# A change to a kernel

A Trainium2 kernel in raw Bass. Each change is traced through the code before it is run; then its result is given, and at the end why.

## The inputs

From the reference program:

~~~python
kernel_name = 'mk_gnn_resnorm_d2_gnn_r8_46cb7a'
~~~

The reference program's inputs, by name, type and shape:

~~~text
x: float32 [6250, 256]
src: int32 [106250]
dst: int32 [106250]
L0_gnn_hyperedge_attr: float32 [1250, 256]
L0_gnn_W: float32 [256, 256]
L0_gnn_att: float32 [1, 8, 64]
L1_gnn_W_gc: float32 [256, 256]
L1_gnn_b_gc: float32 [256]
L1_gnn_W_res: float32 [256, 256]
L1_gnn_b_res: float32 [256]
L1_gnn_Wg: float32 [256, 64]
L1_gnn_bg: float32 [64]
L1_gnn_w1: float32 [64, 256, 512]
L1_gnn_b1: float32 [64, 512]
L1_gnn_w2: float32 [64, 512, 256]
L1_gnn_b2: float32 [64, 256]
L1_gnn_gamma: float32 [256]
L1_gnn_beta: float32 [256]
~~~

## The kernel

This version passes the check below. Parts that the changes do not touch are left out, as marked.

~~~python
from contextlib import ExitStack
import concourse.bass as bass
from concourse import mybir
F32 = mybir.dt.float32
F16 = mybir.dt.float16
BF16 = mybir.dt.bfloat16
I32 = mybir.dt.int32
I16 = mybir.dt.int16
ALU = mybir.AluOpType
ACT = mybir.ActivationFunctionType
X = mybir.AxisListType.X
P = 128
NODES, FEAT = 6250, 256
NTILE = -(-NODES // P)
LAST = NODES - (NTILE - 1) * P
EDGES = 106250
STEP = 17
EFULL = EDGES // P
EREST = EDGES - P * EFULL
ECOLS = EFULL + 1
ECOL = -(-ECOLS // 2) * 2
PAIR = 2 * P
NT = -(-2 * (EDGES // PAIR + NTILE) // 16) * 16
NTM = 4 * P
HEADS, CH = 8, 32
HYPER = 1250
HC = HYPER + 1
HCH = 10
SKIP = float(1 << 20)
BANK = 512
# ... lines 31 to 33 left out
SLOTS = EXPERTS * CAP
# ... lines 35 to 39 left out
class Order:
    def __init__(self, eng, sem):
        self.eng, self.sem, self.base, self.n = eng, sem, 0, 0
    def on(self, eng):
        self.eng = eng
        return self
# ... lines 46 to 57 left out
        self.sem, self.total = sem, 0
# ... lines 59 to 64 left out
HALVES = 5
EARLY = PER * NTILE
class EdgeScatter:
    def __init__(self, table, slot, pay, done):
        self.table, self.slot, self.pay, self.done = table, slot, pay, done
        self.landed, self.n = [0, 0], 0
    def on(self, pool):
        self.pool, self.bound = pool, pool.to_reg(P * NT - 1)
        return self
    def columns(self, first, last):
        for c in range(first, last):
            g = self.n // STEP % 2
            if self.n % STEP == 0 and self.landed[g]:
                self.pool.wait_ge(self.done[g], self.landed[g])
            self.pool.indirect_dma_start(self.table[:, :], bass.IndirectOffsetOnAxis(ap=self.slot[:, c:c + 1], axis=0),
                                         self.pay[:, c, :], None, bounds_check=self.bound,
                                         oob_is_err=False).then_inc(self.done[g], 16)
            self.landed[g] += 16
            self.n += 1
    def finish(self):
        for u in range(2):
            if self.landed[u]:
                self.pool.wait_ge(self.done[u], self.landed[u])
def banks(base, width):
    return [(c, min(BANK, width - c)) for c in range(0, width, BANK)]
def phase_rank(nc, k):
    with ExitStack() as ctx:
        sb = lambda n, s, d: ctx.enter_context(nc.sbuf_tensor(n, s, d))
        ps = lambda n, s, d: ctx.enter_context(nc.psum_tensor(n, s, d))
        sem = k.sem
        HIGH = 64
        ROWS = HIGH + NTILE
        key = sb("key", [P, 2, ECOL], I32)
        keyi = sb("keyi", [P, 2, ECOL], I32)
# ... lines 99 to 108 left out
        offp = sb("off_parts", [ROWS, ECOL], F16)
        diag = sb("diag", [NTILE, NTILE], F32)
        tiles = sb("tiles", [P, NTILE], F32)
        tilesi = sb("tilesi", [P, NTILE], I32)
        ends = sb("ends", [P, NTILE], F32)
        base = sb("base", [P, ROWS], F32)
        basec = sb("base_column", [ROWS, 1], F32)
        tnum = sb("tnum", [P, 4], F32)
# ... lines 117 to 123 stand in the diff
        s_kset = sem("keys_padded")
# ... lines 125 to 132 stand in the diff
        s_run = sem("totals_scanned")
        s_tot = sem("totals_spread")
# ... lines 135 to 138 left out
        s_cp = sem("bucket_slots_taken")
        s_tabs = sem("tables_ready")
        s_out, stored = k.stores(48)
        block = ctx.enter_context(nc.Block())
        halves = banks(0, ECOL)
        eqa = k.big1[:, :, :].rearrange("p i n -> p (i n)").bitcast(F16)[:, 0:EQA * ECOL].rearrange("p (b t) -> p b t", b=EQA)
        eq = [eqa[:, b, :] if b < EQA else eqb[:, b - EQA, :] for b in range(NTILE)]
        @block.sync
        def _(sp):
            sp.wait_ge(s_kset, 1)
# ... lines 149 to 156 stand in the diff
            sp.wait_ge(s_out, stored)
# ... lines 158 to 164 stand in the diff
                               base=0, pattern=[[1, P]], channel_multiplier=-1).then_inc(s_const, 1)
            o(pool.memset(k.ident[:, :], 0.0))
            pool.affine_select(out=k.ident[:, :], in_=k.ident[:, :], compare_op=ALU.not_equal, fill=1.0,
# ... lines 168 to 172 left out
            o(pool.affine_select(out=sel[:, :, :], in_=sel[:, :, :], compare_op=ALU.not_equal, fill=1.0,
                                 base=0, pattern=[[-1, NTILE], [0, P]], channel_multiplier=1))
            pool.affine_select(out=sel[:, :, :], in_=sel[:, :, :], compare_op=ALU.not_equal, fill=1.0,
# ... lines 176 to 178 left out
            pool.memset(wide1[:, :], 1.0).then_inc(s_const, 1)
            pool.iota(k.iota[:, :], [[1, P]], base=0, channel_multiplier=0,
# ... lines 181 to 187 stand in the diff
            act.activation(upper16[:, :], k.upper[:, :], ACT.Copy).then_inc(s_u16, 1)
        @block.tensor
        def _(pe):
            pe.wait_ge(s_const, 8)
            pe.wait_ge(s_u16, 1)
            for j in range(2):
# ... lines 194 to 204 left out
                for b in range(NTILE):
                    n = j * NTILE + b
                    if n >= 2:
                        pe.wait_ge(s_cp, n - 1)
# ... lines 209 to 214 left out
        def _(dve):
            o = k.order.on(dve)
            dve.memset(key[:, :, :], NTILE * P).then_inc(s_kset, 1)
            o(dve.memset(base[:, :], 0.0))
            dve.wait_ge(s_keys, 64)
            for j in range(2):
                o(dve.tensor_scalar(keyi[:, 1, :], key[:, j, :], 7, None, ALU.arith_shift_right))
                o(dve.tensor_copy(bucket[:, :], keyi[:, 1, :]))
# ... lines 223 to 234 stand in the diff
                dve.sem_inc(s_run, 1)
                dve.wait_ge(s_tot, j + 1)
                o(dve.tensor_scalar(tiles[:, :], pB[:, 0, 0:NTILE], float(PAIR - 1), None, ALU.add))
# ... lines 238 to 240 left out
                o(dve.tensor_scalar(tiles[:, :], tiles[:, :], 1.0, 2.0, ALU.max, ALU.mult))
# ... lines 242 to 254 left out
                o(dve.memset(slotf[:, :, :], float(1 << 24)))
                for b in range(NTILE):
                    n = j * NTILE + b
                    dve.wait_ge(s_v, n + 1)
                    if b >= 2:
# ... lines 260 to 271 stand in the diff
                o(dve.tensor_scalar(tabf[:, 2 - j, :], tabf[:, j, :], float(NTILE - 1), None, ALU.min))
                if j == 0:
# ... lines 274 to 276 left out
def phase_project(nc, k):
    with ExitStack() as ctx:
# ... lines 279 to 284 stand in the diff
        xT = sb("xT", [P, 2, 2, P], F32)
# ... lines 286 to 295 stand in the diff
        s_tr = sem("x_transposed")
# ... lines 297 to 302 stand in the diff
        s_out, stored = k.stores(16)
        idle = k.idle
        block = ctx.enter_context(nc.Block())
# ... lines 306 to 334 stand in the diff
            act.sem_inc(s_cp, 2)
            def project(t, u, dst):
                act.wait_ge(s_tr, t + 1)
                act.activation(xT[:, u, :, :], pT[:, u, :, :], ACT.Copy).then_inc(s_xT, 1)
                act.wait_ge(s_mm, t + 1)
# ... lines 340 to 358 stand in the diff
                for c in range(2):
                    last = pe.transpose(pT[:, u, c, :], xin[:, u, c * P:(c + 1) * P], k.ident[:, :])
                last.then_inc(s_tr, 1)
            def project(t, u):
                pe.wait_ge(s_xT, t + 1)
                pe.sem_inc(s_xfree, 1)
                pe.wait_ge(s_cp, t + 1)
                pe.sem_inc(idle["pe"], 1)
# ... lines 367 to 411 stand in the diff
        snap = sb("snap", [P, 2, HC], F32)
        lc = sb("log_counts", [P, 2, HC], F32)
        none = sb("no_edge", [P, 2, HC], F32)
# ... lines 415 to 421 stand in the diff
        s_mm = sem("counted")
# ... lines 423 to 431 left out
        s_fill = sem("DS_prefilled")
        idle = k.idle
# ... lines 434 to 440 stand in the diff
            sp.wait_ge(s_in, loaded)
            with sp.Fori(0, NT // Q) as i:
                for q in range(Q // 2):
                    bucket = sp.value_load(tab[0:1, bass.ds(i * (Q // 2) + q, 1)], min_val=0, max_val=NTILE)
                    sp.wait_ge(s_evac, bucket + 1)
                    sp.sem_inc(s_go, 1)
        @block.gpsimd
        def _(pool):
            pool.wait_ge(s_z, 7)
            pool.wait_ge(s_fill, 16)
            scatter = k.targets.on(pool)
# ... lines 452 to 470 left out
        def _(dve):
            dve.memset(snap[:, 1, :], 0.0).then_inc(s_z, 1)
            dve.memset(fill[:, :, 0:1], -1.0).then_inc(s_z, 1)
            dve.memset(fill[:, :, 1:2], 0.0).then_inc(s_z, 1)
# ... lines 475 to 478 left out
            dve.wait_ge(s_in, loaded)
            with dve.Fori(0, NT // (U * Q)) as i:
                for u in range(U):
# ... lines 482 to 484 left out
                    for q in range(Q):
                        e = edges[:, bass.ds(n * Q + q, 1), :].rearrange("p a b -> p (a b)")
                        dve.tensor_scalar(ohn[:, u, q, :], k.iota16[:, 0:P], e[:, 0:1], None, ALU.is_equal).then_inc(s_oh, 1)
                        dve.tensor_scalar(ohe[:, u, q, :], k.iota16[:, :], e[:, 1:2], None, ALU.is_equal).then_inc(s_oh, 1)
        @block.tensor
        def _(pe):
# ... lines 491 to 496 left out
            with pe.Fori(0, NT // (U * Q)) as i:
                for u in range(U):
                    n = i * U + u
                    for q in range(Q):
                        pe.wait_ge(s_oh, n * (2 * Q) + 2 * q + 2)
# ... lines 502 to 511 left out
        def _(act):
            act.sem_inc(s_evac, 1)
            act.wait_ge(s_z, 7)
            act.wait_ge(s_in, loaded)
            def snapshot(b, u):
# ... lines 517 to 521 left out
                act.activation(snap[:, u, :], run[:, 0:HC], ACT.Copy, accum_out=k.degrun[:, bass.ds(b, 1)]).then_inc(s_snap, 1)
                act.wait_ge(s_snap, b + 1)
                act.sem_inc(s_evac, 1)
            def logs(b, u, joined):
# ... lines 526 to 538 left out
                act.dma_start(k.LC[bass.ds(b, 1), :, :].rearrange("a p n -> (a p) n"), lc[:, u, :]).then_inc(s_LC[u], 16)
# ... lines 540 to 555 left out
def phase_softmax(nc, k):
    with ExitStack() as ctx:
        sb = lambda n, s, d: ctx.enter_context(nc.sbuf_tensor(n, s, d))
        ps = lambda n, s, d: ctx.enter_context(nc.psum_tensor(n, s, d))
        sem = k.sem
# ... lines 561 to 582 left out
        s_x = sem("leaky_ready")
# ... lines 584 to 591 left out
        idle = k.idle
        block = ctx.enter_context(nc.Block())
        row = lambda t, i: t[:, bass.ds(i, 1), :].rearrange("p a n -> p (a n)")
        @block.sync
        def _(sp):
            sp.dma_start(nb[:, :, :], k.bT[:, 0:HC].partition_broadcast(P)).then_inc(s_b, 16)
            for u in range(2):
                sp.dma_start(lc[:, u, :], k.LC[u, :, :]).then_inc(s_lc[u], 16)
            def load(i, u):
                sp.wait_ge(s_m, i * HEADS + HEADS)
                sp.sem_inc(idle["sp"], 1)
                sp.dma_start(lc[:, u, :], k.LC[bass.ds(i + 2, 1), :, :].rearrange("a p n -> (a p) n")).then_inc(s_lc[u], 16)
            with sp.Fori(0, NTILE // 2 - 1) as i:
                for u in range(2):
                    load(i * 2 + u, u)
            load(NTILE - 3, 0)
        @block.gpsimd
        def _(pool):
            scatter = k.targets.on(pool)
            for h in range(2 * NTILE):
                if h:
                    pool.wait_ge(s_pm, h + 2)
                first = min(EARLY + h * HALVES, ECOLS)
                scatter.columns(first, min(first + HALVES, ECOLS))
            scatter.finish()
        @block.vector
        def _(dve):
# ... lines 619 to 622 left out
            dve.tensor_scalar(a2[:, :, HEADS:], k.a[:, :, :], -0.2, None, ALU.mult).then_inc(s_a2, 1)
            dve.wait_ge(s_b, 16)
            def leaky(i, u, h):
                dve.wait_ge(s_low, i * HEADS + h + 1)
                dve.scalar_tensor_tensor(Pb[:, h, :], nb[:, h, :], ai[:, u, h:h + 1], low[:, h % HALF, :],
                                         ALU.subtract, ALU.min).then_inc(s_x, 1)
            def masked(i, u, h):
                dve.wait_ge(s_x, i * HEADS + h + 1)
# ... lines 631 to 637 left out
            def scale(i, u, g):
# ... lines 639 to 641 left out
                dve.tensor_tensor(xs[:, hs, :], row(k.big1, i)[:, g * HALF * CH:(g + 1) * HALF * CH].rearrange("p (h c) -> p h c", c=CH),
                                  rs[:, u, hs].unsqueeze(2).to_broadcast([P, HALF, CH]), ALU.mult).then_inc(s_xs, 1)
            def half(i, u, g, before, loaded):
# ... lines 645 to 652 left out
                if g == 0:
                    dve.wait_ge(s_lc[u], loaded)
# ... lines 655 to 686 left out
        def _(act):
# ... lines 688 to 691 left out
            def split(i, u):
                act.activation(ai[:, u, :], row(a2, i), ACT.Copy).then_inc(s_ai, 1)
            def lower(i, u, h, used):
                if used is not None:
                    act.wait_ge(s_x, used)
# ... lines 697 to 707 left out
            def keep(i, u):
# ... lines 709 to 711 left out
                act.activation(row(k.rD, i), rs[:, u, :], ACT.Copy).then_inc(s_kept, 1)
# ... lines 713 to 766 left out
def phase_messages_back(nc, k):
    with ExitStack() as ctx:
        sb = lambda n, s, d: ctx.enter_context(nc.sbuf_tensor(n, s, d))
        ps = lambda n, s, d: ctx.enter_context(nc.psum_tensor(n, s, d))
        sem = k.sem
        Q, B = 4, 4
        NI = NT // Q
        ROW = FEAT + HEADS
# ... lines 775 to 781 stand in the diff
        ohT = sb("ohTS", [P, 2, Q, P], BF16)
        u3 = sb("u3", [P, NTILE, 3, 2 * HEADS], BF16)
        rest = sb("u_rest", [P, NTILE, 2 * HEADS], F32)
        uq = sb("uq", [P, 2, Q // 2, 3, 2 * HEADS], BF16)
        rows = sb("rowsS", [P, B, Q, ROW], F32)
        z = sb("zS", [P, Q, HEADS], F32)
        low = sb("lowS", [P, Q, HEADS], F32)
        w = sb("wS", [P, 2, Q, HEADS], F32)
# ... lines 790 to 796 stand in the diff
        s_oe = sem("oe_ready")
# ... lines 798 to 801 left out
        s_oh = sem("source_oh_ready")
# ... lines 803 to 812 left out
        idle = k.idle
        block = ctx.enter_context(nc.Block())
# ... lines 815 to 821 stand in the diff
        @block.gpsimd
        def _(pool):
            bound = pool.to_reg(HCH * P - 1)
            pool.wait_ge(s_tb, 16)
            pool.wait_ge(s_idx, 1)
            for n in range(NI):
                if n >= B:
                    pool.wait_ge(s_mm, (n - B) * (Q // 2) + Q // 2)
                for q in range(Q):
                    pool.indirect_dma_start(rows[:, n % B, q, :], None, k.OEB[:, :],
                                            bass.IndirectOffsetOnAxis(ap=idx[:, n * Q + q:n * Q + q + 1], axis=0),
                                            bounds_check=bound).then_inc(s_g[n % B], 16)
        @block.tensor
        def _(pe):
            pe.wait_ge(s_in, loaded)
# ... lines 837 to 848 left out
            pe.wait_ge(s_oe, HCH // 2 + 1)
            def transpose(n, u):
                pe.wait_ge(s_oh, n + 1)
                pe.wait_ge(s_Tc, n + 1)
                pe.sem_inc(idle["pe"], 1)
                for q in range(Q):
                    last = pe.transpose(pO[:, u % 2, q, :], oh[:, u % B, q, :], k.ident[:, :])
                last.then_inc(s_T, 1)
# ... lines 857 to 893 left out
        def _(act):
            act.wait_ge(s_in, loaded)
# ... lines 896 to 901 left out
            def buckets(n, u):
                at = [act.value_load(tab[0:1, bass.ds(n * (Q // 2) + q, 1)], min_val=0, max_val=NTILE - 1) for q in range(Q // 2)]
                act.wait_ge(s_U, n + 1)
                act.sem_inc(idle["act"], 1)
                for q in range(Q // 2):
                    act.activation(uq[:, u % 2, q, :, :].rearrange("p s n -> p (s n)"),
                                   u3[:, bass.ds(at[q], 1), :, :].rearrange("p a s n -> p (a s n)"), ACT.Copy).then_inc(s_uq, 1)
# ... lines 909 to 935 left out
        def _(dve):
# ... lines 937 to 946 left out
            dve.memset(k.big1[:, :, :], 0.0).then_inc(s_z, 1)
            dve.wait_ge(s_in, loaded)
            dve.tensor_scalar(idx[:, :], edges[:, :, 1], 0.0, None, ALU.max).then_inc(s_idx, 1)
# ... lines 950 to 959 left out
            def prepare(n, u):
                dve.tensor_tensor(oh[:, u % B, :, :], k.iota[:, :].unsqueeze(1).to_broadcast([P, Q, P]),
                                  edges[:, bass.ds(n * Q, Q), 0:1].to_broadcast([P, Q, P]), ALU.is_equal).then_inc(s_oh, 1)
# ... lines 963 to 972 left out
            def weigh(n, u):
                r = rows[:, u % B, :, 0:FEAT].rearrange("p q (h c) -> p q h c", c=CH)
                dve.wait_ge(s_e, n + 1)
                dve.tensor_tensor(r, r, w[:, u % 2, :, :].unsqueeze(3).to_broadcast([P, Q, HEADS, CH]), ALU.mult).then_inc(s_mul, 1)
# ... lines 977 to 989 left out
            def step(n, u, gathered, more):
                at = buckets(n - 1)
# ... lines 992 to 999 left out
            def last(n, u, gathered):
                at = buckets(n - 1)
# ... lines 1002 to 1016 left out
def phase_first_norm(nc, k):
    with ExitStack() as ctx:
        sb = lambda n, s, d: ctx.enter_context(nc.sbuf_tensor(n, s, d))
        ps = lambda n, s, d: ctx.enter_context(nc.psum_tensor(n, s, d))
        sem = k.sem
        K = 7
# ... lines 1023 to 1033 left out
        s_w = sem("W_gc_loaded")
        s_e = sem("target_edges_loaded")
        s_x = [sem("xc_loaded0"), sem("xc_loaded1")]
# ... lines 1037 to 1048 left out
        block = ctx.enter_context(nc.Block())
        rows = lambda t, r, n: t[r * K * P:(r * K + n) * P, :].rearrange("(i p) n -> p i n", p=P)
        @block.sync
        def _(sp):
            def load(r):
# ... lines 1054 to 1057 left out
                sp.dma_start(xc[:, u, 0:full, :], rows(k.x, r, full)).then_inc(s_x[u], 16)
                if full < K:
                    sp.dma_start(xc[0:LAST, u, full, :], k.x[(NTILE - 1) * P:NODES, :]).then_inc(s_x[u], 16)
# ... lines 1061 to 1075 left out
        def _(pool):
            pool.wait_ge(s_e, 32)
            pool.tensor_copy(k.idxT[:, :], k.edgesT[:, :, 1]).then_inc(s_gi, 1)
            pool.memset(k.big2[:, :, :], 0.0).then_inc(s_gi, 1)
# ... lines 1080 to 1166 left out
def phase_gather(nc, k):
    with ExitStack() as ctx:
        sb = lambda n, s, d: ctx.enter_context(nc.sbuf_tensor(n, s, d))
        ps = lambda n, s, d: ctx.enter_context(nc.psum_tensor(n, s, d))
        sem = k.sem
        Q, B = 4, 4
        edges, tab, idx = k.edgesT, k.tabT, k.idxT
        oh = sb("ohT", [P, B, Q, P], F32)
        rows = sb("rows", [P, B, Q, FEAT + 1], F32)
# ... lines 1176 to 1184 left out
        s_w, loaded = k.inputs(48)
        s_m0 = sem("ones_column_set")
        s_oh = sem("oh_ready")
# ... lines 1188 to 1199 left out
        idle = k.idle
        block = ctx.enter_context(nc.Block())
# ... lines 1202 to 1212 left out
                sp.sem_inc(idle["sp"], 1)
# ... lines 1214 to 1221 left out
        def _(pool):
            bound = pool.to_reg(NTILE * P - 1)
            for n in range(NI):
                if n >= B:
                    pool.wait_ge(s_mm, (n - B) * (Q // 2) + Q // 2)
                for q in range(Q):
                    pool.indirect_dma_start(rows[:, n % B, q, 0:FEAT], None, k.H[:, :],
                                            bass.IndirectOffsetOnAxis(ap=idx[:, n * Q + q:n * Q + q + 1], axis=0),
                                            bounds_check=bound).then_inc(s_g[n % B], 16)
# ... lines 1231 to 1312 left out
def phase_route(nc, k):
    with ExitStack() as ctx:
        sb = lambda n, s, d: ctx.enter_context(nc.sbuf_tensor(n, s, d))
        ps = lambda n, s, d: ctx.enter_context(nc.psum_tensor(n, s, d))
        sem = k.sem
        G, E = 7, EXPERTS
# ... lines 1319 to 1331 left out
        first = sb("first", [P, G], F32)
# ... lines 1333 to 1335 left out
        slot = sb("slot", [P, NTILE, 2], F32)
# ... lines 1337 to 1352 left out
        s_w, loaded = k.inputs(32)
# ... lines 1354 to 1372 left out
        block = ctx.enter_context(nc.Block())
# ... lines 1374 to 1409 left out
        def _(pe):
# ... lines 1411 to 1419 left out
            def logits(t):
                r, i = t // G, t % G
                pe.wait_ge(s_x3T, t + 1)
                if i == 0 and r >= 2:
                    pe.wait_ge(s_L, r - 1)
                for c in range(2):
                    last = pe.matmul(pL[:, r % 2, i * E:(i + 1) * E], x3T[:, t % 2, c, :], Wg[:, c, :], start=(c == 0), stop=(c == 1))
                last.then_inc(s_lg, 1)
# ... lines 1428 to 1448 left out
        def _(act):
            act.wait_ge(s_sq, 1)
            act.activation(din[:, :], din[:, :], ACT.Sqrt).then_inc(s_sq, 1)
            for t in range(NTILE):
                act.wait_ge(s_tr3, t + 1)
                if t >= 2:
                    act.wait_ge(s_lg, t - 1)
                act.activation(x3T[:, t % 2, :, :].rearrange("p c n -> p (c n)"), p3[:, t % 2, 0:2 * P], ACT.Copy).then_inc(s_x3T, 1)
            act.wait_ge(s_dv, 1)
            act.activation(k.gate[:, 1, :], v[:, 1, :], ACT.Exp).then_inc(s_ex, 1)
        @block.vector
        def _(dve):
# ... lines 1461 to 1501 left out
            def place(r):
                u = r % 2
                rank = pR[:, u, 0:G * E].rearrange("p (i e) -> p i e", e=E)
                dve.wait_ge(s_pr, r + 1)
                o(dve.tensor_scalar(M[:, :, :], rank, float(CAP), SKIP, ALU.is_ge, ALU.mult))
                o(dve.tensor_tensor(pos[:, :, :], rank, along(ebase[:, :]), ALU.add))
                dve.sem_inc(s_prf, 1)
                o(dve.tensor_tensor(pos[:, :, :], pos[:, :, :], M[:, :, :], ALU.add))
                for j in range(2):
                    o(dve.tensor_tensor(M[:, :, :], A[j][:, r * G:(r + 1) * G, :], pos[:, :, :], ALU.mult))
                    o(dve.tensor_reduce(slot[:, r * G:(r + 1) * G, j], M[:, :, :], X, ALU.add))
                if r == NR - 1:
                    o(dve.tensor_scalar(slot[:, NTILE - 1, :], slot[:, NTILE - 1, :], padskip[:, :], None, ALU.add))
                dve.tensor_copy(sidx[:, r * G:(r + 1) * G, :], slot[:, r * G:(r + 1) * G, :]).then_inc(s_idx, 1)
# ... lines 1516 to 1555 left out
def phase_experts(nc, k):
    with ExitStack() as ctx:
        sb = lambda n, s, d: ctx.enter_context(nc.sbuf_tensor(n, s, d))
        ps = lambda n, s, d: ctx.enter_context(nc.psum_tensor(n, s, d))
        sem = k.sem
# ... lines 1561 to 1578 left out
        s_in, loaded = k.inputs(48)
# ... lines 1580 to 1594 left out
        idle = k.idle
        block = ctx.enter_context(nc.Block())
# ... lines 1597 to 1602 left out
        def _(sp):
# ... lines 1604 to 1610 left out
            def load(t, u, i):
                e = sp.value_load(tab[0:1, bass.ds(t, 1)], min_val=0, max_val=EXPERTS - 1)
                at = sp.value_load(tab[0:1, bass.ds(t + 2 * P, 1)], min_val=0, max_val=SLOTS // P)
                sp.wait_ge(s_y, t + 1)
                sp.sem_inc(idle["sp"], 1)
# ... lines 1616 to 1674 left out
        def _(act):
            act.wait_ge(s_in, loaded)
            act.sem_inc(s_g, 2)
            act.wait_ge(s_b, 1)
            def body(t, u, i):
                e = act.value_load(tab[0:1, bass.ds(t, 1)], min_val=0, max_val=EXPERTS - 1)
                act.wait_ge(s_h, t + 3)
                act.wait_ge(s_y, t + B - 1)
                act.sem_inc(idle["act"], 1)
                for c in range(HK):
                    last = act.activation(hT[:, u % 2, c, :], pH[:, u % 2, c, :], ACT.Gelu, bias=b1T[:, c, bass.ds(e, 1)])
                last.then_inc(s_g, 1)
            tiles(act, body)
        @block.vector
        def _(dve):
            o = k.order.on(dve)
            dve.memset(ones3[:, :], 1.0).then_inc(s_o3, 1)
            dve.wait_ge(s_in, loaded)
# ... lines 1693 to 1701 left out
            def rows(t, u):
# ... lines 1703 to 1720 left out
        def _(pool):
            pool.sem_inc(s_yfree, 2)
            def store(t, u, stored):
                pool.wait_ge(s_yc, t + 3)
                pool.sem_inc(idle["pool"], 1)
                pool.dma_start(k.ybuf[bass.ds(t * P, P), :], y[:, u, :]).then_inc(s_st[u], 16)
                pool.wait_ge(s_st[u], stored)
                pool.sem_inc(s_yfree, 1)
            with pool.Fori(0, MT // 2) as i:
                for u in range(2):
                    store(i * 2 + u, u, i * 16 + 16)
            store(MT - 1, 0, 16 * (MT // 2) + 16)
def phase_last_norm(nc, k):
    with ExitStack() as ctx:
        sb = lambda n, s, d: ctx.enter_context(nc.sbuf_tensor(n, s, d))
        ps = lambda n, s, d: ctx.enter_context(nc.psum_tensor(n, s, d))
        sem = k.sem
        K, B, S = 7, 6, 4
        NR = NTILE // K
        rows = sb("crows", [P, B, 2, FEAT], F32)
# ... lines 1741 to 1752 left out
        s_in, loaded = k.inputs(32)
# ... lines 1754 to 1770 left out
        block = ctx.enter_context(nc.Block())
        @block.sync
        def _(sp):
            sp.dma_start(gb[:, 0, :], k.gamma.partition_broadcast(P)).then_inc(s_in, 16)
            sp.dma_start(gb[:, 1, :], k.beta.partition_broadcast(P)).then_inc(s_in, 16)
            for r in range(NR):
                sp.wait_ge(s_o, (r + 1) * K)
                full = K if r < NR - 1 else K - 1
                sp.dma_start(k.out[r * K * P:(r * K + full) * P, :].rearrange("(i p) n -> p i n", p=P),
                             k.big1[:, r * K:r * K + full, :]).then_inc(s_out, 16)
            sp.dma_start(k.out[(NTILE - 1) * P:NODES, :], k.big1[0:LAST, NTILE - 1, :]).then_inc(s_out, 16)
            sp.wait_ge(s_out, stored)
        @block.gpsimd
        def _(pool):
# ... lines 1785 to 1796 left out
            for r in range(NR):
                x = k.big1[:, r * K:(r + 1) * K, :]
                pool.tensor_tensor(x, x, offset[:, :].unsqueeze(1).to_broadcast([P, K, FEAT]), ALU.add).then_inc(s_xo, 1)
        @block.tensor
        def _(pe):
            for t in range(K):
                pe.wait_ge(s_y, t + 1)
                last = pe.matmul(pc[:, 0, 0:FEAT], k.ones[:, :], k.big2[:, t, 0:FEAT], start=(t == 0), stop=(t == K - 1))
            last.then_inc(s_p, 1)
            for t in range(NTILE):
                last_tile = t == NTILE - 1
                if last_tile:
                    pe.wait_ge(s_mask, 1)
                w = mask if last_tile else k.ones
                pe.wait_ge(s_f, t + 1)
                pe.matmul(pc[:, 1, 0:FEAT], w[:, :], k.big2[:, t, 0:FEAT], start=(t == 0), stop=last_tile)
                pe.wait_ge(s_sq, t + 1)
                pe.matmul(pc[:, 2, 0:FEAT], w[:, :], sq[:, t % S, :], start=(t == 0), stop=last_tile).then_inc(s_sum, 1)
# ... lines 1815 to 1835 left out
        def _(dve):
            o = k.order.on(dve)
            dve.wait_ge(s_in, loaded)
# ... lines 1839 to 1883 left out
            def finish(r):
                sl = slice(r * K, (r + 1) * K)
                dve.wait_ge(s_rd, r + 1)
                o(dve.reciprocal(rstd[:, sl], rstd[:, sl]))
                o(dve.scalar_tensor_tensor(nmr[:, sl], mv[:, sl, 0], -1.0, rstd[:, sl], ALU.mult, ALU.mult))
                dve.sem_inc(s_n, 1)
# ... lines 1890 to 1894 left out
PHASES = [phase_rank, phase_project, phase_count, phase_softmax, phase_messages_back, phase_first_norm, phase_gather, phase_route,
          phase_experts, phase_last_norm]
def gnn_resnorm_kernel(nc, x, src, dst, attr, W, att, W_gc, b_gc, W_res, b_res, Wg, bg, w1, b1, w2, b2, gamma, beta, out):
    with ExitStack() as ctx:
        k = Ctx()
        k.x, k.src, k.dst, k.attr, k.W, k.att, k.out = x, src, dst, attr, W, att, out
        k.W_gc, k.b_gc, k.W_res, k.b_res, k.Wg, k.bg = W_gc, b_gc, W_res, b_res, Wg, bg
        k.w1, k.b1, k.w2, k.b2, k.gamma, k.beta = w1, b1, w2, b2, gamma, beta
        k.sem = lambda n: ctx.enter_context(nc.semaphore(n))
# ... lines 1904 to 1907 left out
        k.idle = {e: k.sem("idle_" + e) for e in ("pool", "act", "pe", "sp", "dve")}
        k.inputs = Shared(k.sem("inputs_loaded"))
        k.stores = Shared(k.sem("stores_landed"))
# ... lines 1911 to 1917 stand in the diff
        k.total = k.dram("total_counts", (P, HC), F32)
        k.OEB = k.dram("hyperedge_rows", (HCH * P, FEAT + HEADS), F32)
        k.H = k.dram("h_table", (NTILE * P, FEAT), F32)
        k.xbuf = k.dram("expert_inputs", (SLOTS + P, FEAT), F32)
        k.ybuf = k.dram("expert_outputs", (MT * P, FEAT), F32)
        k.b2parts = k.dram("output_bias_parts", (EXPERTS, 3, FEAT), BF16)
        k.etab = k.dram("expert_of_tile", (1, 4 * P), I32)
# ... lines 1925 to 1931 left out
        k.bE = sb("bE", [P, HCH, HEADS], F32)
        k.ends = sb("ends_int", [P, NTILE], I32)
# ... lines 1934 to 1936 left out
        k.big1 = sb("big1", [P, NTILE, FEAT], F32)
        lasting, k.sem = k.sem, early_sem
# ... lines 1939 to 1958 stand in the diff
        nc.clear_and_free_semaphores(early)
        nc.all_engine_barrier()
        k.sem = lasting
        k.gate = sb("gate", [P, 2, NTILE], F32)
        k.gidx = sb("gather_slot", [P, NTILE, 2], I32)
        k.big2 = sb("big2", [P, NTILE, FEAT + 1], F32)
        with ExitStack() as targets:
# ... lines 1966 to 1971 left out
        for phase in PHASES[7:]:
# ... lines 1973 to 1991 left out
~~~

## The check

Each version is built for the chip and then run in the instruction-level simulator with its race detector on. The run must end, and the outputs must be finite and agree with the reference within bounds. A version can fail by a data race, a semaphore race, a deadlock, NaN or inf, wrong values, a read of memory that it has not written, or a refusal by the build. The simulator fills memory that was never written with NaN and refuses most reads of bytes that still belong to an earlier tile.

## Change 1, to the kernel above

~~~diff
--- before.py
+++ after.py
@@ -117,7 +117,6 @@
         cmp = sb("cmp", [P, 4, NTILE], F32)
         tabf = sb("tabf", [P, 3, 4], F32)
         tabi = sb("tabi", [P, 3, 4], I32)
-        fill = sb("fill", [P, NT, 2], F32)
         T = ps("column_totals", [P, 2 * BANK], F32)
         V = ps("slots_by_bucket", [P, 2, 2 * BANK], F32)
         pB = ps("bucket_totals", [P, 2, BANK], F32)
@@ -125,8 +124,6 @@
         s_keys = sem("keys_loaded")
         s_const = sem("constants_ready")
         s_pool = sem("pool_order_a")
-        s_fillr = sem("fill_ready")
-        s_fill = sem("slots_prefilled")
         s_u16 = sem("upper16_ready")
         s_eq = sem("bucket_onehots_ready")
         s_T = sem("column_totals_summed")
@@ -149,8 +146,6 @@
             for j, e in enumerate((k.src, k.dst)):
                 sp.dma_start(key[:, j, 0:EFULL], e[0:P * EFULL].rearrange("(p t) -> p t", t=EFULL)).then_inc(s_keys, 16)
                 sp.dma_start(key[0:EREST, j, EFULL:EFULL + 1], e[P * EFULL:EDGES].rearrange("(p t) -> p t", t=1)).then_inc(s_keys, 16)
-            sp.wait_ge(s_fillr, 1)
-            sp.dma_start(k.SS.rearrange("(p t) c -> p t c", p=P), fill[:, :, :]).then_inc(s_fill, 16)
             sp.wait_ge(s_tabs, 1)
             for j in range(3):
                 sp.dma_start(k.tab[j, :].rearrange("(p t) -> p t", p=P), tabi[:, j, :]).then_inc(s_out, 16)
@@ -158,7 +153,6 @@
         @block.gpsimd
         def _(pool):
             o = Order(pool, s_pool)
-            pool.memset(fill[:, :, :], -1.0).then_inc(s_fillr, 1)
             pool.memset(k.ones[:, :], 1.0).then_inc(s_const, 1)
             o(pool.memset(k.upper[:, :], 1.0))
             pool.affine_select(out=k.upper[:, :], in_=k.upper[:, :], compare_op=ALU.is_gt, fill=0.0,
@@ -181,7 +175,6 @@
                       allow_small_or_imprecise_dtypes=True).then_inc(s_const, 1)
             pool.iota(k.iota16[:, :], [[1, HC]], base=0, channel_multiplier=0,
                       allow_small_or_imprecise_dtypes=True).then_inc(s_const, 1)
-            pool.wait_ge(s_fill, 16)
         @block.scalar
         def _(act):
             act.wait_ge(s_const, 8)
@@ -223,12 +216,13 @@
                 for b in range(NTILE):
                     dve.tensor_scalar(eq[b], bucket[:, :], float(b), None, ALU.is_equal).then_inc(s_eq, 1)
                 o(dve.tensor_scalar(keyi[:, 0, :], key[:, j, :], P - 1, None, ALU.bitwise_and))
-                o(dve.tensor_copy(k.pay[:, j, :, 0], keyi[:, 0, :]))
                 if j == 0:
-                    o(dve.tensor_scalar(k.pay[:, 0, :, 1], key[:, 1, :], float(HYPER), None, ALU.min))
+                    o(dve.tensor_scalar(k.pay1[:, :, 0], keyi[:, 0, :], 1.0, None, ALU.add))
+                    o(dve.tensor_scalar(k.pay1[:, :, 1], key[:, 1, :], float(HYPER), 1.0, ALU.min, ALU.add))
                     dve.wait_ge(s_const, 8)
                 else:
-                    o(dve.tensor_copy(k.pay[:, 1, :, 1], key[:, 0, :]))
+                    o(dve.tensor_copy(k.pay[:, :, 0], keyi[:, 0, :]))
+                    o(dve.tensor_copy(k.pay[:, :, 1], key[:, 0, :]))
                 dve.wait_ge(s_T, j + 1)
                 o(dve.tensor_tensor_scan(run[:, :], wide1[:, :], T[0:ROWS, 0:ECOL], 0.0, ALU.mult, ALU.add))
                 o(dve.tensor_scalar(diag[:, :], k.ident[0:NTILE, 0:NTILE], run[0:NTILE, ECOL - 1:ECOL], None, ALU.mult))
@@ -260,12 +254,14 @@
                         dve.wait_ge(s_cp, n - 1)
                     dve.copy_predicated(slotf[:, b % 2, :], eq[b].bitcast(I16), V[:, n % 2, 0:ECOL]).then_inc(s_cp, 1)
                 dve.wait_ge(s_cp, (j + 1) * NTILE)
-                slot = (k.slotS, k.slotD)[j]
                 o(dve.tensor_tensor(slotf[:, 0, :], slotf[:, 0, :], slotf[:, 1, :], ALU.min))
                 o(dve.tensor_scalar(keyi[:, 0, :], slotf[:, 0, :], MIDDLE, None, ALU.add))
                 o(dve.tensor_scalar(keyi[:, 1, :], keyi[:, 0, :], 7, None, ALU.arith_shift_right))
                 o(dve.tensor_scalar(keyi[:, 0, :], keyi[:, 0, :], P - 1, None, ALU.bitwise_and))
-                o(dve.scalar_tensor_tensor(slot[:, :], keyi[:, 0, :], float(NT), keyi[:, 1, :], ALU.mult, ALU.add))
+                if j == 0:
+                    o(dve.tensor_copy(k.place[:, :, :], keyi[:, :, :]))
+                else:
+                    o(dve.scalar_tensor_tensor(k.slotD[:, :], keyi[:, 0, :], float(NT), keyi[:, 1, :], ALU.mult, ALU.add))
                 o(dve.tensor_tensor(cmp[:, :, :], ends[:, :].unsqueeze(1).to_broadcast([P, 4, NTILE]),
                                     tnum[:, :].unsqueeze(2).to_broadcast([P, 4, NTILE]), ALU.is_le))
                 o(dve.tensor_reduce(tabf[:, j, :], cmp[:, :, :], X, ALU.add))
@@ -279,6 +275,10 @@
         sb = lambda n, s, d: ctx.enter_context(nc.sbuf_tensor(n, s, d))
         ps = lambda n, s, d: ctx.enter_context(nc.psum_tensor(n, s, d))
         sem = k.sem
+        RING = 16
+        ROUNDS = ECOL // RING
+        HEAD = ECOL - (NTILE // 2) * 2 * RING
+        HNT = NT // 2
         W = sb("W", [P, 2, FEAT], F32)
         attb = sb("attb", [P, HEADS, 2 * CH], F32)
         xin = sb("xin", [P, 2, FEAT], F32)
@@ -286,10 +286,15 @@
         eh = sb("eh", [P, HCH, FEAT], F32)
         prod = sb("prod", [P, 7 * FEAT], F32)
         bTs = sb("bTs", [HEADS, HCH * P], F32)
+        ohp = sb("onehot_row", [P, RING, 2, P], F16)
+        oht = sb("onehot_tile", [P, RING, NT], F16)
+        pl = ps("placed_sums", [P, 4, BANK], F32)
         pT = ps("pT", [P, 2, 2, P], F32)
         pX = ps("pX", [P, 2, BANK], F32)
         pC = ps("pC", [P, BANK], F32)
+        assert ECOL % RING == 0 and HEAD == 4 * RING and HCH % 2 == 0
         s_w = sem("w_loaded")
+        s_att = sem("att_loaded")
         s_x = [sem("x_loaded0"), sem("x_loaded1")]
         s_xfree = sem("x_free")
         s_xz = sem("x_buffers_zeroed")
@@ -297,6 +302,8 @@
         s_xT = sem("xT_ready")
         s_mm = sem("projected")
         s_cp = sem("projection_copied")
+        s_oh = sem("place_onehots_ready")
+        s_pl = sem("column_placed")
         s_b = sem("b_ready")
         s_bT = sem("bT_ready")
         s_bTs = sem("bT_copied")
@@ -306,29 +313,24 @@
         @block.sync
         def _(sp):
             sp.dma_start(W[:, :, :], k.W.rearrange("(c p) n -> p c n", p=P)).then_inc(s_w, 16)
-            sp.dma_start(attb[:, :, :], k.att[0, :, :].partition_broadcast(P)).then_inc(s_w, 16)
             sp.wait_ge(s_xz, 1)
+            for c in range(HCH):
+                rows = min(P, HYPER - c * P)
+                sp.wait_ge(s_xfree, c + 1)
+                sp.dma_start(xin[0:rows, c % 2, :], k.attr[c * P:c * P + rows, :]).then_inc(s_x[c % 2], 16)
+                if rows < P:
+                    sp.dma_start(xin[rows:rows + 1, c % 2, :], k.attr[HYPER - 1:HYPER, :]).then_inc(s_x[c % 2], 16)
+                if c == 1:
+                    sp.dma_start(attb[:, :, :], k.att[0, :, :].partition_broadcast(P)).then_inc(s_att, 16)
             with sp.Fori(0, NTILE // 2) as i:
                 for u in range(2):
-                    sp.wait_ge(s_xfree, i * 2 + u + 1)
+                    sp.wait_ge(s_xfree, i * 2 + u + HCH + 1)
                     sp.dma_start(xin[:, u, :], k.x[bass.ds((i * 2 + u) * P, P), :]).then_inc(s_x[u], 16)
-            sp.wait_ge(s_xfree, NTILE)
+            sp.wait_ge(s_xfree, NTILE + HCH)
             sp.dma_start(xin[0:LAST, 0, :], k.x[(NTILE - 1) * P:NODES, :]).then_inc(s_x[0], 16)
-            for c in range(HCH):
-                t = NTILE + c
-                rows = min(P, HYPER - c * P)
-                sp.wait_ge(s_xfree, t + 1)
-                sp.dma_start(xin[0:rows, t % 2, :], k.attr[c * P:c * P + rows, :]).then_inc(s_x[t % 2], 16)
-                if rows < P:
-                    sp.dma_start(xin[rows:rows + 1, t % 2, :], k.attr[HYPER - 1:HYPER, :]).then_inc(s_x[t % 2], 16)
             sp.wait_ge(s_bTs, 3)
             sp.dma_start(k.bT[:, :], bTs[:, :]).then_inc(s_out, 16)
             sp.wait_ge(s_out, stored)
-        @block.gpsimd
-        def _(pool):
-            scatter = k.sources.on(pool)
-            scatter.columns(0, ECOLS)
-            scatter.finish()
         @block.scalar
         def _(act):
             act.sem_inc(s_xfree, 2)
@@ -340,19 +342,33 @@
                 act.sem_inc(idle["act"], 1)
                 act.activation(dst, pX[:, u, 0:FEAT], ACT.Copy).then_inc(s_cp, 1)
             row = lambda t: k.big1[:, bass.ds(t, 1), :].rearrange("p a n -> p (a n)")
-            with act.Fori(0, NTILE // 2) as i:
-                for u in range(2):
-                    project(i * 2 + u, u, row(i * 2 + u))
-            project(NTILE - 1, 0, row(NTILE - 1))
             for c in range(HCH):
-                project(NTILE + c, (NTILE + c) % 2, eh[:, c, :])
+                project(c, c % 2, eh[:, c, :])
             act.wait_ge(s_bT, 1)
             act.activation(bTs[:, 0:BANK], pC[0:HEADS, :], ACT.Copy, scale=-1.0).then_inc(s_bTs, 1)
             act.activation(bTs[:, BANK:2 * BANK], pX[0:HEADS, 0, :], ACT.Copy, scale=-1.0).then_inc(s_bTs, 1)
             act.activation(bTs[:, 2 * BANK:HCH * P], pX[0:HEADS, 1, 0:2 * P], ACT.Copy, scale=-1.0).then_inc(s_bTs, 1)
+            with act.Fori(0, NTILE // 2) as i:
+                for u in range(2):
+                    project(i * 2 + u + HCH, u, row(i * 2 + u))
+            project(HCH + NTILE - 1, 0, row(NTILE - 1))
         @block.tensor
         def _(pe):
-            pe.wait_ge(s_w, 32)
+            pe.wait_ge(s_xz, 3)
+            for g in range(4):
+                last = pe.matmul(pl[:, g, 0:HNT], ohp[:, 0, 0, :], oht[:, 0, 0:HNT], start=True, stop=True)
+            last.then_inc(s_pl, 1)
+            pe.wait_ge(s_pl, 1)
+            pe.sem_inc(s_pl, RING - 1)
+            pe.wait_ge(s_w, 16)
+            def place(n, r):
+                pe.wait_ge(s_oh, n * 2 + 2)
+                pe.sem_inc(idle["pe"], 1)
+                for q in range(2):
+                    for g in range(2):
+                        last = pe.matmul(pl[:, 2 * q + g, 0:HNT], ohp[:, r, q, :], oht[:, r, g * HNT:(g + 1) * HNT],
+                                         start=False, stop=True, skip_group_check=True)
+                last.then_inc(s_pl, 1)
             def transpose(u, loaded):
                 pe.wait_ge(s_x[u], loaded)
                 pe.sem_inc(idle["pe"], 1)
@@ -367,45 +383,76 @@
                 for c in range(2):
                     last = pe.matmul(pX[:, u, 0:FEAT], xT[:, u, c, :], W[:, c, :], start=(c == 0), stop=(c == 1))
                 last.then_inc(s_mm, 1)
-            with pe.Fori(0, NTILE // 2) as i:
-                for u in range(2):
-                    transpose(u, i * 16 + 16)
-                    project(i * 2 + u, u)
-            transpose(0, 16 * (NTILE // 2) + 16)
-            project(NTILE - 1, 0)
             for c in range(HCH):
-                t = NTILE + c
-                transpose(t % 2, 16 * (t // 2) + 16 + (16 if c == HCH - 1 else 0))
-                project(t, t % 2)
+                transpose(c % 2, 16 * (c // 2) + 16 + (16 if c == HCH - 1 else 0))
+                for n in range(c * 4, c * 4 + 4):
+                    place(n, n % RING)
+                project(c, c % 2)
+            for n in range(HCH * 4, HEAD - 12):
+                place(n, n % RING)
             pe.wait_ge(s_b, 1)
-            pe.wait_ge(s_cp, NTILE + HCH + 2)
+            pe.wait_ge(s_cp, HCH + 2)
             for c in range(HCH):
                 out = (pC[0:HEADS, :], pX[0:HEADS, 0, :], pX[0:HEADS, 1, :])[c // 4][:, (c % 4) * P:(c % 4 + 1) * P]
                 last = pe.transpose(out, k.bE[:, c, :], k.ident[:, :])
             last.then_inc(s_bT, 1)
+            for n in range(HEAD - 12, HEAD):
+                place(n, n % RING)
+            pe.wait_ge(s_bTs, 3)
+            with pe.Fori(0, NTILE // 2) as i:
+                for u in range(2):
+                    transpose(u, i * 16 + 16 * (HCH // 2) + 16 + 16 * u)
+                    for r in range(RING // 2):
+                        place(i * (2 * RING) + HEAD + u * RING + r, r)
+                    project(i * 2 + u + HCH, u)
+                    for r in range(RING // 2, RING):
+                        place(i * (2 * RING) + HEAD + u * RING + r, r)
+            transpose(0, 16 * (NTILE // 2) + 16 * (HCH // 2) + 16)
+            project(HCH + NTILE - 1, 0)
         @block.vector
         def _(dve):
             o = k.order.on(dve)
             dve.memset(xin[:, :, :], 0.0).then_inc(s_xz, 1)
-            dve.wait_ge(s_w, 32)
+            dve.memset(ohp[:, 0, 0, :], 0.0).then_inc(s_xz, 1)
+            dve.memset(oht[:, 0, :], 0.0).then_inc(s_xz, 1)
+            def onehots(first, last):
+                with dve.Fori(first, last) as i:
+                    for r in range(RING):
+                        n = i * RING + r
+                        dve.wait_ge(s_pl, n + 1)
+                        dve.sem_inc(idle["dve"], 1)
+                        at = lambda q: k.place[:, q, bass.ds(n, 1)]
+                        e = k.pay1[:, bass.ds(n, 1), :].rearrange("p a q -> p (a q)")
+                        dve.scalar_tensor_tensor(ohp[:, r, :, :], k.iota16[:, 0:P].unsqueeze(1).to_broadcast([P, 2, P]), at(0),
+                                                 e.unsqueeze(2).to_broadcast([P, 2, P]), ALU.is_equal, ALU.mult).then_inc(s_oh, 1)
+                        dve.tensor_scalar(oht[:, r, :], k.iota16[:, 0:NT], at(1), None, ALU.is_equal).then_inc(s_oh, 1)
             def logits(dst, rows, n, half):
                 w = attb[:, :, half * CH:(half + 1) * CH].unsqueeze(1).to_broadcast([P, n, HEADS, CH])
                 pv = prod[:, 0:n * FEAT].rearrange("p (i h c) -> p i h c", h=HEADS, c=CH)
                 o(dve.tensor_tensor(pv, rows.rearrange("p i (h c) -> p i h c", c=CH), w, ALU.mult))
                 o(dve.tensor_reduce(dst, pv, X, ALU.add))
-            for r in range(NTILE // 7):
-                dve.wait_ge(s_cp, 7 * r + 9)
-                logits(k.a[:, 7 * r:7 * r + 7, :], k.big1[:, 7 * r:7 * r + 7, :], 7, 0)
+            onehots(0, 3)
+            dve.wait_ge(s_att, 16)
             for r in range(2):
-                dve.wait_ge(s_cp, NTILE + 5 * r + 7)
+                dve.wait_ge(s_cp, 5 * r + 7)
                 logits(k.bE[:, 5 * r:5 * r + 5, :], eh[:, 5 * r:5 * r + 5, :], 5, 1)
             dve.sem_inc(s_b, 1)
+            at = 3
+            for r in range(NTILE // 7):
+                last = min(13 + 7 * r, ROUNDS)
+                onehots(at, last)
+                at = last
+                dve.wait_ge(s_cp, HCH + 7 * r + 9)
+                logits(k.a[:, 7 * r:7 * r + 7, :], k.big1[:, 7 * r:7 * r + 7, :], 7, 0)
+            dve.wait_ge(s_pl, ECOL + RING)
+            for q in range(2):
+                o(dve.tensor_scalar(k.edgesS[:, :, q].rearrange("p (g t) -> p g t", g=2), pl[:, 2 * q:2 * q + 2, 0:HNT], -1.0, None, ALU.add))
 def phase_count(nc, k):
     with ExitStack() as ctx:
         sb = lambda n, s, d: ctx.enter_context(nc.sbuf_tensor(n, s, d))
         sem = k.sem
         Q, U = 4, 4
-        edges = sb("edges", [P, NT, 2], F32)
+        edges = k.edgesS
         tab = sb("tabrow", [1, NTM], I32)
         ohn = sb("onehot_node", [P, U, Q, P], BF16)
         ohe = sb("onehot_edge", [P, U, Q, HC], BF16)
@@ -415,7 +462,7 @@
         tiny = sb("tiny", [P, 2], F32)
         fill = sb("fillD", [P, NT, 2], F32)
         run = ctx.enter_context(nc.psum_tensor("running", [P, 3 * BANK], F32))
-        s_in, loaded = k.inputs(32)
+        s_in, loaded = k.inputs(16)
         s_tot, stored = k.stores(16)
         s_z = sem("zeros_ready")
         s_oh = sem("onehots_ready")
@@ -434,7 +481,6 @@
         block = ctx.enter_context(nc.Block())
         @block.sync
         def _(sp):
-            sp.dma_start(edges[:, :, :], k.SS.rearrange("(p t) c -> p t c", p=P)).then_inc(s_in, 16)
             sp.dma_start(tab[:, :], k.tab[0:1, :]).then_inc(s_in, 16)
             sp.wait_ge(s_z, 7)
             sp.dma_start(k.DS.rearrange("(p t) c -> p t c", p=P), fill[:, :, :]).then_inc(s_fill, 16)
@@ -775,7 +821,7 @@
         Rl = sb("R_last", [P, HYPER], F32)
         binv = sb("binv", [P, HYPER], F32)
         oeb = sb("oeb", [P, HCH, ROW], F32)
-        edges = sb("edgesS", [P, NT, 2], F32)
+        edges = k.edgesS
         tab = sb("tabrowS", [1, NTM], I32)
         idx = sb("idxS", [P, NT], I32)
         oh = sb("ohS", [P, B, Q, P], F32)
@@ -790,7 +836,7 @@
         pO = ps("pO", [P, 2, Q, P], F32)
         pU = ps("pU", [P, 2, BANK], F32)
         pm = ps("pmS", [P, 2 * (Q // 2), BANK], F32)
-        s_in, loaded = k.inputs(48)
+        s_in, loaded = k.inputs(32)
         s_bc = sem("column_sums")
         s_sc = sem("oe_scaled")
         s_tp = sem("oe_transposed")
@@ -815,7 +861,6 @@
         @block.sync
         def _(sp):
             sp.dma_start(Rl[:, :], k.total[:, 0:HYPER]).then_inc(s_in, 16)
-            sp.dma_start(edges[:, :, :], k.SS.rearrange("(p t) c -> p t c", p=P)).then_inc(s_in, 16)
             sp.dma_start(tab[:, :], k.tab[2:3, :]).then_inc(s_in, 16)
             sp.wait_ge(s_oe, HCH // 2 + 1)
             sp.dma_start(k.OEB.rearrange("(c p) n -> p c n", p=P), oeb[:, :, :]).then_inc(s_tb, 16)
@@ -1911,7 +1956,6 @@
         k.order = Order(None, k.sem("dve_order"))
         k.dram = lambda n, s, d: nc.dram_tensor(n, s, d, kind="Internal").ap()
         sb = lambda n, s, d: ctx.enter_context(nc.sbuf_tensor(n, s, d))
-        k.SS = k.dram("slots_by_source", (P * NT, 2), F32)
         k.DS = k.dram("slots_by_target", (P * NT, 2), F32)
         k.tab = k.dram("tile_tables", (3, NTM), I32)
         k.LC = k.dram("negative_log_counts", (NTILE, P, HC), F32)
@@ -1939,20 +1983,21 @@
         sort = ExitStack()
         with sort:
             k.oeT = sort.enter_context(nc.sbuf_tensor("oeT", [P, 2, HCH * P], F32))
+            k.edgesS = sort.enter_context(nc.sbuf_tensor("edgesS", [P, NT, 2], F32))
             with ExitStack() as edges:
                 eb = lambda n, s, d: edges.enter_context(nc.sbuf_tensor(n, s, d))
                 k.iota16 = eb("iota16", [P, HC], F16)
                 k.degrun = eb("running_degree", [P, NTILE], F32)
                 k.slotD = eb("target_slot", [P, ECOL], I32)
-                k.pay = eb("pay", [P, 2, ECOL, 2], F32)
-                k.targets = EdgeScatter(k.DS, k.slotD, k.pay[:, 1, :, :], [k.sem("target_edges_scattered0"), k.sem("target_edges_scattered1")])
+                k.pay = eb("pay", [P, ECOL, 2], F32)
+                k.targets = EdgeScatter(k.DS, k.slotD, k.pay, [k.sem("target_edges_scattered0"), k.sem("target_edges_scattered1")])
                 with ExitStack() as sources:
                     ub = lambda n, s, d: sources.enter_context(nc.sbuf_tensor(n, s, d))
-                    k.slotS = ub("source_slot", [P, ECOL], I32)
-                    k.sources = EdgeScatter(k.SS, k.slotS, k.pay[:, 0, :, :], [k.sem("source_edges_scattered0"), k.sem("source_edges_scattered1")])
-                    for phase in PHASES[:3]:
+                    k.place = ub("source_place", [P, 2, ECOL], F32)
+                    k.pay1 = ub("pay_plus_one", [P, ECOL, 2], F32)
+                    for phase in PHASES[:2]:
                         phase(nc, k)
-                for phase in PHASES[3:4]:
+                for phase in PHASES[2:4]:
                     phase(nc, k)
             for phase in PHASES[4:5]:
                 phase(nc, k)
~~~

### Trace

1. Hunks in order.
 - Rank: `fill`, `s_fillr`, `s_fill`, the SS prefill DMA, the Pool memset and Pool's final wait go.
 - Rank, vector: j=0 payload goes to `k.pay1` with +1. j=1 goes to `k.pay`, now `[P, ECOL, 2]`. j=0 slots go to `k.place`, j=1 slots to `k.slotD`.
 - Project: constants RING, ROUNDS, HEAD, HNT. New SBUF `ohp`, `oht`; new PSUM `pl` (4 banks); new `s_att`, `s_oh`, `s_pl`.
 - Project, sync: attr tiles load before node tiles, `attb` on `s_att`. The Pool scatter block goes.
 - Project, ACT/PE: hyperedge projections come first, and `place` calls are interleaved on PE.
 - Project, vector: two more memsets, `onehots` loops, reordered logits, final write of `k.edgesS`.
 - Count and messages_back: `edges = k.edgesS`, load DMAs gone, `k.inputs` 32→16 and 48→32.
 - Top: `k.SS`, `slotS` and `k.sources` gone; `edgesS` in the `sort` scope; `place` and `pay1` live for `PHASES[:2]`.

2. Constants. NTILE=49, LAST=106, EFULL=830, ECOLS=831, ECOL=832. NT: 106250//256=415, 2*(415+49)=928, a multiple of 16. HNT=464, ROUNDS=52, HEAD=832-24*32=64=4*16, HCH=10. The assert holds. `k.iota16` has 1251 columns, so `0:NT` fits, and fp16 holds these integers exactly.

3. PSUM. `pl` has 4 banks, `pT` 2*2*128 fp32 = 1, `pX` 2, `pC` 1: exactly 8. Each matmul writes 464 fp32 into one bank.

4. SBUF in project. Locals: W, attb, xin, xT 2048 each; eh 10240; prod 7168; bTs 5120; ohp 8192; oht 29696: 68608 B. Visible outer tensors: big1 50176, oeT 10240, edgesS 7424, iota16 2502, slotD 3328, pay, place and pay1 6656 each: about 94 KB. The sum is near 163 KB plus small tensors, far from 208 KiB. Rank grows by 27392-24064=3328 B. Softmax grows by 7424-6656=768 B. Those totals cannot be formed; growth is small.

5. Meaning of the placement. Formerly the slot was `keyi0*NT + keyi1`, and SS was read as `(p t) c -> p t c`, so an edge landed at [keyi0, keyi1]. Now `ohp[e,q,m] = (m == place0)*pay1[q]` and `oht[e,t] = (t == place1)`. The matmul contracts over the 128 edges and gives out[m,t]. Block `pl[2*q+g]` holds columns g*464 onward. The final `(g t) -> p g t` with g=2 matches it. Subtracting 1 gives the payload, and -1 in empty slots, as the old fill did.
 Are values exact? The payload is at most 1251, exact in fp16, with fp32 accumulation, and one edge occupies each slot. Padded edges have key 6272, bucket 49, so `slotf` stays 1<<24. After the shift keyi1 is about 131072, above 927, so their `oht` row is zero. MIDDLE is left out, but was in the same sum before.

6. Who writes the new operands? `k.place` is a copy of both `keyi` halves, taken after the shift and the and, over all 832 columns. `k.pay1` has both components written over all columns, since `key` was memset and then loaded. `at(0)` and `at(1)` are `[P,1]` fp32 scalars. The STT inputs are `[P,2,P]` broadcasts, all SBUF starting at partition 0. Legal.

7. Accumulation bits. PE waits `s_xz` 3, which covers the zeroing of `ohp[:,0,0,:]` and `oht[:,0,:]`, then issues four `start=True` matmuls of zeros. These write zeros and set bits over 464 columns in all four banks. Could the later `start=True` transposes or projections clear them? The Trainium skill's PSUM page confines the clear to the output's bank, and pT, pX, pC are other banks. Every `place` matmul thus adds.

8. `s_pl` arithmetic. The initial matmul makes 1, then `pe.wait_ge(s_pl, 1)` and `sem_inc` of 15 make 16. place(n) leaves 17+n. Vector, column n, waits n+1: columns 0..15 pass at 16, and column 16 waits 17, meaning place(0) has finished reading slot 0. Column 0 waits 1, after the zero matmuls have read slot 0. The end is 16+832=848=ECOL+RING, so the last read of `pl` follows every write. Can different increments meet one wait? The PE wait on 1 orders matmul before sem_inc, and the Trainium skill's TensorE page has matmuls complete in program order. Closed.

9. `s_oh`: two increments per column from one FIFO engine; place(n) waits 2n+2. The loop index `i*32+64+u*16+r` is r mod 16, and reaches 831 at i=23, u=1, r=15. The slot matches.

10. Loads. `s_xfree` starts at 2. Attr c waits c+1; node t waits t+11; the last waits 59=48+11. `s_x[0]` after attr is 80, `s_x[1]` is 80+16=96, for the split c=9 load of 98 rows plus one. PE waits at c=9: 64+16+16=96. Node i,u: 96+16i for u=0, 112+16i for u=1. The last: 384+80+16=480, and the total is 80+25*16=480. A buffer is refilled only after `s_xT` proved its transposes were consumed. Leftover rows of the last tiles hold older finite data, since `xin` was zeroed first.

11. Head deadlock? PE runs places 0..39 inside the ten projections, then 40..51. Vector makes only 0..47 before `s_att` and `s_cp` 7 and 12. `s_cp` 12 needs ten projections and places 0..39 only, so vector continues through logits and `s_b`, then makes 48 onward. PE place(48) is met without PE having to pass `s_b`. Vector column 47 needs place(31), reached at c=7. Closed. The `attb` load is issued at c=1, with no dependence on logits.

12. Middle deadlock? For group r vector makes columns up to 207+112r, then waits `s_cp` 19+7r. Projecting tile 7r+6 needs columns up to 64+16(7r+6)+7=167+112r, already made. Making column 207+112r needs place(191+112r), in the second half of tile 7r+7, which depends on ACT and loads alone plus columns already made. At r=6 rounds 48..51 are made, then 61=2+10+49 is awaited. Closed.

13. PSUM sharing. `pT` halves share a bank. Between transposes PE always passes `s_xT`, so ACT has read the bank; `place` touches `pl` only. bT transposes write `pX` after `s_cp` 12; the first node projection reuses it after `s_bTs` 3. Both close. The bE reads follow `s_b`.

14. ACT order matches PE: t=0..9, bTs copies, then t=10..58. `xT[:,u]` is rewritten after `s_mm` of t-2 was awaited earlier on ACT. `s_w` 16 covers only W, all PE needs. SP's wait `s_xz` 1 meets the xin memset, the first of three in-order increments on one queue.

15. Later phases. Count issues one input DMA (16), messages_back two (32). `edgesS` outlives both in `sort`; its final writes are passed through `o`. `pay1` and `place` are not read after project in the printed lines. No printed line still names `k.SS` or `k.sources`. `k.targets` reads `pay[:, c, :]` with the new 3-D shape, written in the j=1 branch.

16. Weighing. No fault was found. The riskiest access is the ring reuse of `ohp`/`oht` and the final read of `pl`; `dve.wait_ge(s_pl, n + 1)` and `dve.wait_ge(s_pl, ECOL + RING)` close them. What remains is space in unseen totals and acceptance of `start=False` after a closed group, for which `skip_group_check=True` is given. The forecast is a pass.

Verdict before the run: it passes the check (chance of passing: 84 in 100).

### Result

The version passed the check. It also gave the right result on a Trainium2 chip.

## Why change 1 passed

A near version failed with a semaphore race:

~~~text
SemaphoreRace: PE (I-1619) waits for semaphore $125 w_loaded >= 16, which can be met by SP (I-1448) (incremented it to 16) and also by SP (I-1454) (incremented it to 32): on hardware the wait may pass after either.
~~~

From that version to this one:

~~~diff
--- before.py
+++ after.py
@@ -295,4 +295,5 @@
         assert ECOL % RING == 0 and HEAD == 4 * RING and HCH % 2 == 0
         s_w = sem("w_loaded")
+        s_att = sem("att_loaded")
         s_x = [sem("x_loaded0"), sem("x_loaded1")]
         s_xfree = sem("x_free")
@@ -321,5 +322,5 @@
                     sp.dma_start(xin[rows:rows + 1, c % 2, :], k.attr[HYPER - 1:HYPER, :]).then_inc(s_x[c % 2], 16)
                 if c == 1:
-                    sp.dma_start(attb[:, :, :], k.att[0, :, :].partition_broadcast(P)).then_inc(s_w, 16)
+                    sp.dma_start(attb[:, :, :], k.att[0, :, :].partition_broadcast(P)).then_inc(s_att, 16)
             with sp.Fori(0, NTILE // 2) as i:
                 for u in range(2):
@@ -432,5 +433,5 @@
                 o(dve.tensor_reduce(dst, pv, X, ALU.add))
             onehots(0, 3)
-            dve.wait_ge(s_w, 32)
+            dve.wait_ge(s_att, 16)
             for r in range(2):
                 dve.wait_ge(s_cp, 5 * r + 7)
~~~

In the change PE waits only for `W`: its wait falls from `pe.wait_ge(s_w, 32)` to `pe.wait_ge(s_w, 16)`, while `attb` is loaded later for the vector engine.

Nothing makes the `attb` load follow that PE wait or the landing of `W`. SP's gates at c=0 and c=1 are `s_xfree` 1 and 2, both granted by `act.sem_inc(s_xfree, 2)`. SP can therefore issue `attb` before PE has passed.

The near version let both DMAs raise `s_w`. The message says so: `w_loaded >= 16` can be met by SP I-1448 (to 16) and by SP I-1454 (to 32). By order and totals these are the `W` and `attb` loads.

The deciding rule is in the message and agrees with the Trainium skill's DMA page: a DMA's 16 comes from engines finishing independently. Two DMAs in flight on one semaphore can fill a partial count before the first has landed. PE could then read an incomplete `W`.

Here `.then_inc(s_att, 16)` with `dve.wait_ge(s_att, 16)` leaves `s_w` one producer. The kernel before the change shared `s_w` safely, because both PE and vector waited for 32, the full sum.

The trace in hindsight. The forecast was right. Step 14 closes the risk that broke the near version, "`s_w` 16 covers only W", but in one clause; it does not say that `attb` may be in flight at that wait, and step 16 names the ring reuse as riskiest instead.

The ring counts recount: place(n) leaves 17+n, column 16 waits 17, and the end is 848. The loads recount to 96 at c=9 and 480 for the last node tile.

The pass settles step 16's doubts about space and about `start=False` with `skip_group_check=True`. Step 5 leans on `MIDDLE`, which is left out, and the correct result supports it.

To carry over. When a change lowers a wait on a load semaphore because one consumer needs fewer loads, check that no other DMA which is ordered neither after that wait nor after the landing of the loads it counts raises the same semaphore; otherwise give the later load its own.
